# A change to a kernel

A Trainium2 kernel in Tile. Each change is traced through the code before it is run; then its result is given, and at the end why.

## The inputs

From the reference program:

~~~python
kernel_name = 'mk_conv_attn_hybrid_d2_conv_nchw256_68f6f3'
~~~

The reference program's inputs, by name, type and shape:

~~~text
x: float32 [2, 256, 64, 64]
L0_conv_W_in: float32 [256, 512]
L0_conv_conv_w: float32 [256, 4]
L0_conv_conv_b: float32 [256]
L0_conv_W_x: float32 [256, 48]
L0_conv_W_dt: float32 [16, 256]
L0_conv_b_dt: float32 [256]
L0_conv_A_log: float32 [256, 16]
L0_conv_D: float32 [256]
L0_conv_W_out: float32 [256, 256]
L1_attn_ln_gamma: float32 [256]
L1_attn_ln_beta: float32 [256]
L1_attn_f_in_proj_w: float32 [1024, 256]
L1_attn_f_conv_w: float32 [512, 1, 4]
L1_attn_f_conv_b: float32 [512]
L1_attn_f_x_proj_w: float32 [48, 512]
L1_attn_f_dt_proj_w: float32 [512, 16]
L1_attn_f_dt_proj_b: float32 [512]
L1_attn_f_A_log: float32 [512, 16]
L1_attn_f_D: float32 [512]
L1_attn_f_out_proj_w: float32 [256, 512]
L1_attn_b_in_proj_w: float32 [1024, 256]
L1_attn_b_conv_w: float32 [512, 1, 4]
L1_attn_b_conv_b: float32 [512]
L1_attn_b_x_proj_w: float32 [48, 512]
L1_attn_b_dt_proj_w: float32 [512, 16]
L1_attn_b_dt_proj_b: float32 [512]
L1_attn_b_A_log: float32 [512, 16]
L1_attn_b_D: float32 [512]
L1_attn_b_out_proj_w: float32 [256, 512]
L1_ffn_Wr: float32 [256, 8]
L1_ffn_br: float32 [8]
L1_ffn_W1: float32 [8, 256, 256]
L1_ffn_b1: float32 [8, 256]
L1_ffn_g1: float32 [8, 256]
L1_ffn_be1: float32 [8, 256]
L1_ffn_m1: float32 [8, 256]
L1_ffn_v1: float32 [8, 256]
L1_ffn_W2: float32 [8, 256, 256]
L1_ffn_b2: float32 [8, 256]
L1_ffn_g2: float32 [8, 256]
L1_ffn_be2: float32 [8, 256]
L1_ffn_m2: float32 [8, 256]
L1_ffn_v2: float32 [8, 256]
L1_ffn_Wo: float32 [8, 256, 256]
L1_ffn_bo: float32 [8, 256]
~~~

## The kernel

This version passes the check below.

~~~python
from contextlib import ExitStack
import concourse.bass as bass
import concourse.tile as tile
from concourse import mybir
from concourse.masks import make_identity
from concourse._compat import with_exitstack
F32 = mybir.dt.float32
AF = mybir.ActivationFunctionType
ALU = mybir.AluOpType
AX = mybir.AxisListType
P = 128
NB, C, L = 2, 256, 4096
KC = C // P
T = 512
NCH = L // T
NS = 16
DTR = 16
QN = NS // 2
TILES = [(r, col, (col - r) % 2) for r, col in ((0, 0), (1, 1), (0, 1), (1, 0))]
POOL_C = {0: 2, 2: 4, 3: 5, 5: 7}
POOL_AT = {0: "b3", 1: "c0 b4 b5", 3: "c2 b6", 4: "c3 b7", 6: "c5 b8 b9", 7: "b10"}
E = 8
V_CW, V_CB, V_DB, V_D, V_A = 0, 4, 5, 6, 7
NV = V_A + NS
M_B, M_G, M_BE, M_M, M_V = range(5)
class Scan:
    def __init__(self, params, w, din, batch, layer, flip):
        self.params, self.din, self.nj = params, din, din // P
        self.batch, self.layer, self.flip = batch, layer, flip
        self.w = w
    def cols(self, c):
        c = NCH - 1 - c if self.flip else c
        return slice(c * T, (c + 1) * T)
class Slots:
    def __init__(self):
        self.at = {}
    def put(self, slot, queue, fn):
        self.at.setdefault((slot, queue), []).append(fn)
    def run(self, slot, queue):
        for fn in self.at.pop((slot, queue), []):
            fn()
    def drain(self, upto):
        for slot in range(upto):
            for queue in ("sp", "pe", "act", "dve", "pool"):
                self.run(slot, queue)
@with_exitstack
def hybrid_kernel(ctx: ExitStack, tc: tile.TileContext, a: dict, out: bass.AP):
    nc = tc.nc
    PSUM = bass.MemoryType.PSUM
    DRAM = bass.MemoryType.DRAM
    const = ctx.enter_context(tc.tile_pool(name="const", bufs=1))
    drp = ctx.enter_context(tc.tile_pool(name="drp", bufs=1, space=DRAM))
    ident = const.tile([P, P], F32, name="ident")
    make_identity(nc, ident)
    mean_w = const.tile([P, P], F32, name="mean_w")
    nc.vector.memset(mean_w, 1.0 / C)
    one_col = const.tile([P, 1], F32, name="one_col")
    nc.vector.memset(one_col, 1.0)
    eps5 = const.tile([P, 1], F32, name="eps5")
    nc.vector.memset(eps5, 1e-5)
    eps10 = const.tile([P, 1], F32, name="eps10")
    nc.vector.memset(eps10, 1e-10)
    t_dram = [drp.tile([P, KC, L], F32, name=f"t_dram{b}") for b in range(NB)]
    n2_dram = [drp.tile([P, NCH, KC, T], F32, name=f"n2_dram{b}") for b in range(NB)]
    def rsqrt(dst, src, eps, scale=1.0):
        nc.scalar.activation(dst, src, AF.Ln, bias=eps, scale=scale)
        nc.scalar.activation(dst, dst, AF.Exp, scale=-0.5)
    def centred(pool, psp, x, tag):
        n = x.shape[2]
        ps = psp.tile([P, T], F32, tag="ps", name=f"mean_{tag}")
        for k in range(KC):
            nc.tensor.matmul(ps[:, :n], mean_w, x[:, k, :], start=(k == 0), stop=(k == KC - 1))
        cen = pool.tile([P, KC, T], F32, tag="cen", name=f"cen_{tag}")
        nc.vector.tensor_tensor(
            cen, x, ps.rearrange("p (o t) -> p o t", o=1).to_broadcast([P, KC, T]), ALU.subtract
        )
        sq = pool.tile([P, KC, T], F32, tag="sq", name=f"sq_{tag}")
        nc.scalar.activation(sq, cen, AF.Square)
        var = psp.tile([P, T], F32, tag="ps", name=f"var_{tag}")
        for k in range(KC):
            nc.tensor.matmul(var, mean_w, sq[:, k, :], start=(k == 0), stop=(k == KC - 1))
        return cen, sq, var
    def over_channels(t):
        return t.rearrange("p (o t) -> p o t", o=1).to_broadcast([P, KC, T])
    with ExitStack() as st:
        wp = st.enter_context(tc.tile_pool(name="wp", bufs=1))
        wk = st.enter_context(tc.tile_pool(name="wk", bufs=1))
        bcp = st.enter_context(tc.tile_pool(name="bcp", bufs=4))
        bcd = st.enter_context(tc.tile_pool(name="bcd", bufs=2, space=DRAM))
        bqp = st.enter_context(tc.tile_pool(name="bqp", bufs=6))
        ps_y = st.enter_context(tc.tile_pool(name="ps_y", bufs=1, space=PSUM))
        ps_d = st.enter_context(tc.tile_pool(name="ps_d", bufs=2, space=PSUM))
        psp = st.enter_context(tc.tile_pool(name="psp", bufs=2, space=PSUM))
        lngb = const.tile([P, 2, KC], F32, name="lngb")
        nc.sync.dma_start(lngb, a["ln_gb"])
        one_row = const.tile([P, 1], F32, name="one_row")
        nc.sync.dma_start(one_row, a["one_row"])
        half = const.tile([P, P], F32, name="half")
        nc.vector.tensor_scalar(half, ident, 0.5, None, ALU.mult)
        blk8 = const.tile([P, P // 8, 8], F32, name="blk8")
        g16 = const.tile([P, P // 8], F32, name="g16")
        nc.vector.tensor_reduce(g16, ident.rearrange("p (g k) -> p g k", k=8), AX.X, ALU.add)
        nc.vector.tensor_scalar(
            blk8, g16.rearrange("p (g o) -> p g o", o=1).to_broadcast([P, P // 8, 8]),
            1.0 / 8, None, ALU.mult,
        )
        blk8 = blk8.rearrange("p g k -> p (g k)")
        def load_weights(job, tag, sl):
            nj, w = job.nj, job.w
            def load():
                vec = wp.tile([P, nj, NV], F32, tag="vec", name=f"vec_{tag}", bufs=2)
                nc.sync.dma_start(vec, job.params["vec"])
                w["vec"] = vec
                w["in"] = wp.tile([P, KC, 2 * job.din], F32, tag="w_in", name=f"w_in_{tag}")
                nc.sync.dma_start(w["in"], job.params["W_in"].rearrange("(k p) n -> p k n", p=P))
                w["x"] = wp.tile([P, nj, P], F32, tag="w_x", name=f"w_x_{tag}")
                nc.sync.dma_start(w["x"], job.params["W_x"].rearrange("(j p) n -> p j n", p=P))
                w["dt"] = wp.tile([P, job.din], F32, tag="w_dt", name=f"w_dt_{tag}")
                nc.sync.dma_start(w["dt"], job.params["W_dt"])
                w["out"] = wp.tile([P, nj, C], F32, tag="w_out", name=f"w_out_{tag}", bufs=2)
                nc.sync.dma_start(
                    w["out"], job.params["W_out"].rearrange("(j p) n -> p j n", p=P)
                )
            def small():
                w["cb"] = wp.tile([P, nj], F32, tag="w_cb", name=f"w_cb_{tag}", bufs=2)
                nc.scalar.mul(w["cb"], w["vec"][:, :, V_CB], 0.5)
                w["a"] = wp.tile([P, nj, NS], F32, tag="w_a", name=f"w_a_{tag}", bufs=2)
                nc.scalar.activation(w["a"], w["vec"][:, :, V_A:], AF.Exp)
                nc.scalar.mul(w["a"], w["a"], -1.0)
                w["conv"] = wp.tile([P, nj, 4, P], F32, tag="w_conv", name=f"w_conv_{tag}")
                w["d"] = wp.tile([P, nj, P], F32, tag="w_d", name=f"w_d_{tag}", bufs=2)
            def diagonals(j):
                for k in range(4):
                    nc.scalar.mul(w["conv"][:, j, k, :], half, w["vec"][:, j, V_CW + k : V_CW + k + 1])
                nc.scalar.mul(w["d"][:, j, :], ident, w["vec"][:, j, V_D : V_D + 1])
            sl.put(0, "sp", load)
            sl.put(1, "act", small)
            for j in range(nj):
                sl.put(1 + j, "act", lambda j=j: diagonals(j))
        def start_job(job, tag):
            job.h = wp.tile([P, NS, job.nj], F32, tag="h_state", name=f"h_state_{tag}", bufs=2)
            job.xs = wk.tile([P, job.nj, T + 3], F32, tag="xs", name=f"xs_{tag}")
            nc.vector.memset(job.xs[:, :, 0:3], 0.0)
        def stats_of(b):
            st6 = wp.tile([P, KC, NCH, nc.vector.BN_STATS_DIM], F32, tag="st6", name=f"st6_{b}")
            return st6
        def group_norm(st6, jobs_of, tag):
            mv = wk.tile([P, KC, 2], F32, tag="mv", name=f"mv_{tag}")
            for k in range(KC):
                nc.vector.bn_aggr(mv[:, k, :], st6[:, k, :, :].rearrange("p c s -> p (c s)"))
            mean, var = mv[:, :, 0], mv[:, :, 1]
            ps = psp.tile([P, T], F32, tag="ps", name=f"gm_{tag}")
            nc.tensor.matmul(ps[:, :KC], blk8, mean, start=True, stop=True)
            dm = wk.tile([P, KC], F32, tag="dm", name=f"dm_{tag}")
            nc.vector.tensor_tensor(dm, mean, ps[:, :KC], ALU.subtract)
            nc.vector.tensor_tensor(dm, dm, dm, ALU.mult)
            nc.vector.tensor_tensor(dm, dm, var, ALU.add)
            ps2 = psp.tile([P, T], F32, tag="ps", name=f"gv_{tag}")
            nc.tensor.matmul(ps2[:, :KC], blk8, dm, start=True, stop=True)
            gs = wp.tile([P, KC], F32, tag="gn_s", name=f"gn_s_{tag}", bufs=2)
            rsqrt(gs, ps2[:, :KC], eps5)
            gb = wp.tile([P, KC], F32, tag="gn_b", name=f"gn_b_{tag}", bufs=2)
            nc.vector.scalar_tensor_tensor(gb, ps[:, :KC], -1.0, gs, ALU.mult, ALU.mult)
            jobs_of.gs, jobs_of.gb = gs, gb
        l0 = dict(W_in=a["l0_W_in"], W_x=a["l0_W_x"], W_dt=a["l0_W_dt"], W_out=a["l0_W_out"], vec=a["l0_vec"])
        lf, lb = (
            {k: a[f"{d}_{k}"] for k in ("W_in", "W_x", "W_dt", "W_out", "vec")} for d in "fb"
        )
        kinds = [(l0, {}, 256, 0, False), (lf, {}, 512, 1, False), (lb, {}, 512, 1, True)]
        jobs = [Scan(p, w, d, b, layer, flip) for p, w, d, layer, flip in kinds for b in range(NB)]
        steps = [(job, c) for job in jobs for c in range(NCH)]
        cks = [{} for _ in steps]
        tags = [f"{n}_{c}" for n in range(len(jobs)) for c in range(NCH)]
        def norm(i, s0, sl):
            (job, c), ck, tag = steps[i], cks[i], tags[i]
            s = job.cols(c)
            b = job.batch
            def alloc():
                ck["nx"] = wk.tile([P, KC, T], F32, tag="nx", name=f"nx_{tag}", bufs=2)
            if job.flip:
                def load():
                    alloc()
                    nc.sync.dma_start(ck["nx"], n2_dram[b][:, NCH - 1 - c, :, :])
                sl.put(s0, "sp", load)
                return
            def load_x():
                alloc()
                ck["x"] = wk.tile([P, KC, T], F32, tag="x", name=f"x_{tag}")
                src = t_dram[b] if job.layer else a["x"][b].rearrange("(k p) l -> p k l", p=P)
                nc.sync.dma_start(ck["x"], src[:, :, s])
            sl.put(max(s0 - 4, 0), "sp", load_x)
            if job.layer == 0:
                def scale():
                    for k in range(KC):
                        nc.scalar.activation(
                            ck["nx"][:, k, :], ck["x"][:, k, :], AF.Identity,
                            bias=job.gb[:, k : k + 1], scale=job.gs[:, k : k + 1],
                        )
                sl.put(s0, "act", scale)
                return
            def mean():
                ck["ps"] = psp.tile([P, T], F32, tag="ps", name=f"mean_{tag}")
                for k in range(KC):
                    nc.tensor.matmul(
                        ck["ps"], mean_w, ck["x"][:, k, :], start=(k == 0), stop=(k == KC - 1)
                    )
            def centre():
                ck["cen"] = wk.tile([P, KC, T], F32, tag="cen", name=f"cen_{tag}")
                nc.vector.tensor_tensor(ck["cen"], ck["x"], over_channels(ck["ps"]), ALU.subtract)
            def square():
                ck["n1"] = wk.tile([P, KC, T], F32, tag="n1", name=f"n1_{tag}")
                nc.scalar.activation(ck["n1"], ck["cen"], AF.Square)
            def variance():
                ck["var"] = psp.tile([P, T], F32, tag="ps", name=f"var_{tag}")
                for k in range(KC):
                    nc.tensor.matmul(
                        ck["var"], mean_w, ck["n1"][:, k, :], start=(k == 0), stop=(k == KC - 1)
                    )
            def roots():
                ck["r1"] = psp.tile([P, T], F32, tag="ps", name=f"r1_{tag}")
                rsqrt(ck["r1"], ck["var"], eps5)
                rsqrt(ck["var"], ck["var"], eps10, scale=1.0 + 1e-5)
            def divide():
                nc.vector.tensor_tensor(ck["n1"], ck["cen"], over_channels(ck["r1"]), ALU.mult)
                nc.vector.tensor_tensor(ck["cen"], ck["cen"], over_channels(ck["var"]), ALU.mult)
            def add():
                nc.gpsimd.tensor_tensor(ck["x"], ck["x"], ck["n1"], ALU.add)
            def affine():
                for k in range(KC):
                    nc.scalar.activation(
                        ck["nx"][:, k, :], ck["cen"][:, k, :], AF.Identity,
                        bias=lngb[:, 1, k : k + 1], scale=lngb[:, 0, k : k + 1],
                    )
            def store():
                nc.sync.dma_start(n2_dram[b][:, c, :, :], ck["nx"])
                nc.sync.dma_start(t_dram[b][:, :, s], ck["x"])
            for d, queue, fn in (
                (0, "pe", mean), (1, "dve", centre), (2, "act", square), (3, "pe", variance),
                (4, "act", roots), (5, "dve", divide), (6, "pool", add), (6, "act", affine),
                (7, "sp", store),
            ):
                sl.put(s0 + d, queue, fn)
        def in_proj(job, ck, m, name):
            ps = psp.tile([P, T], F32, tag="ps", name=name)
            for k in range(KC):
                rhs = ck["nx"][:, k, ::-1] if job.flip else ck["nx"][:, k, :]
                nc.tensor.matmul(
                    ps, job.w["in"][:, k, m * P : (m + 1) * P], rhs,
                    start=(k == 0), stop=(k == KC - 1),
                )
            return ps
        def pair_tile(ck, key, j, tag, bufs):
            if j % 2 == 0:
                ck[key, j // 2] = wk.tile([P, 2, T], F32, tag=key, name=f"{key}_{tag}_{j}", bufs=bufs)
            return ck[key, j // 2][:, j % 2, :]
        def prepare(i, s0, sl, rate=1):
            (job, c), ck, tag = steps[i], cks[i], tags[i]
            nj, w = job.nj, job.w
            def xs(j):
                ps = {}
                def pe():
                    ps[0] = in_proj(job, ck, j, f"xs_{tag}_{j}")
                def act():
                    if j == 0 and c:
                        nc.scalar.copy(job.xs[:, :, 0:3], job.xs[:, :, T : T + 3])
                    nc.scalar.copy(job.xs[:, j, 3:], ps[0])
                return pe, act, None
            def conv(j):
                v = {}
                def pe():
                    v["ps"] = psp.tile([P, T], F32, tag="ps", name=f"conv_{tag}_{j}")
                    for k in range(4):
                        nc.tensor.matmul(
                            v["ps"], w["conv"][:, j, k, :], job.xs[:, j, k : k + T],
                            start=(k == 0), stop=(k == 3),
                        )
                def act():
                    if j == 0:
                        nc.scalar.preload_act_table_set("exp_and_others")
                    v["th"] = wk.tile([P, T], F32, tag="th", name=f"thx_{tag}_{j}", bufs=3)
                    nc.scalar.activation(v["th"], v["ps"], AF.Tanh, bias=w["cb"][:, j : j + 1])
                    nc.scalar.activation(v["th"], v["th"], AF.Identity, bias=one_col)
                def dve():
                    xc = pair_tile(ck, "xc", j, tag, 3)
                    nc.vector.scalar_tensor_tensor(
                        xc, v["ps"], w["cb"][:, j : j + 1], v["th"], ALU.add, ALU.mult
                    )
                return pe, act, dve
            def x_proj():
                v = {}
                def pe():
                    v["ps"] = psp.tile([P, T], F32, tag="ps", name=f"dbc_{tag}")
                    for j in range(nj):
                        nc.tensor.matmul(
                            v["ps"], w["x"][:, j, :], ck["xc", j // 2][:, j % 2, :],
                            start=(j == 0), stop=(j == nj - 1),
                        )
                def act():
                    ck["dbc"] = wk.tile([P, T], F32, tag="dbc", name=f"dbc_{tag}")
                    nc.scalar.activation(ck["dbc"], v["ps"], AF.Identity, bias=one_row)
                    ck["bc"] = bcd.tile([2, NS, T], F32, tag="bc", name=f"bcd_{tag}")
                    nc.sync.dma_start(
                        ck["bc"].rearrange("h s t -> (h s) t"), ck["dbc"][DTR + 1 : DTR + 1 + 2 * NS, :]
                    )
                return pe, act, None
            def softplus(j):
                v = {}
                def pe():
                    v["ps"] = psp.tile([P, T], F32, tag="ps", name=f"dt_{tag}_{j}")
                    nc.tensor.matmul(
                        v["ps"], w["dt"][:, j * P : (j + 1) * P], ck["dbc"], start=True, stop=True
                    )
                def act():
                    if j == 0:
                        nc.scalar.preload_act_table_set("natural_log_exp_and_others")
                    v["th"] = wk.tile([P, T], F32, tag="th", name=f"sp_{tag}_{j}", bufs=3)
                    nc.scalar.activation(v["th"], v["ps"], AF.Abs)
                    nc.scalar.activation(v["th"], v["th"], AF.Exp, scale=-1.0)
                    nc.scalar.activation(v["th"], v["th"], AF.Ln, bias=one_col)
                def dve():
                    dt = pair_tile(ck, "dt", j, tag, 3)
                    nc.vector.scalar_tensor_tensor(dt, v["ps"], 0.0, v["th"], ALU.max, ALU.add)
                    if j % 2:
                        ck["dt_done", j // 2] = True
                return pe, act, dve
            def gate(j):
                v = {}
                def pe():
                    v["ps"] = in_proj(job, ck, nj + j, f"z_{tag}_{j}")
                def act():
                    if j == 0:
                        nc.scalar.preload_act_table_set("exp_and_others")
                    v["th"] = wk.tile([P, T], F32, tag="th", name=f"thz_{tag}_{j}", bufs=3)
                    nc.scalar.activation(v["th"], v["ps"], AF.Tanh, scale=0.5)
                def dve():
                    sz = pair_tile(ck, "sz", j, tag, 4)
                    nc.vector.scalar_tensor_tensor(sz, v["th"], 1.0, v["ps"], ALU.add, ALU.mult)
                return pe, act, dve
            def put(s, fns):
                for d, queue, fn in zip(range(3), ("pe", "act", "dve"), fns):
                    if fn is not None:
                        sl.put(s + d, queue, fn)
            if c == 0:
                if "in" not in w:
                    load_weights(job, tag, sl)
                    s0 = max(s0, 4)
                sl.put(s0, "act", lambda: start_job(job, tag))
            if nj == 2 or rate == 2:
                order = [f(j) for f in (xs, conv) for j in range(nj)]
            else:
                order = [xs(0), xs(1), conv(0), xs(2), conv(1), xs(3), conv(2), conv(3)]
            for n, fns in enumerate(order):
                put(s0 + n // rate, fns)
            s0 += len(order) // rate
            put(s0 + 2, x_proj())
            s0 += 4
            for j in range(nj):
                put(s0 + j // rate, softplus(j))
            s0 += nj // rate
            if i + 1 < len(steps):
                norm(i + 1, s0, sl)
                s0 += 6 if steps[i + 1][0].layer and not steps[i + 1][0].flip else 1
            for j in range(nj):
                put(s0 + j, gate(j))
            return s0 + nj + 2
        quads = [
            (i, jp, n) for i, (job, _) in enumerate(steps) for jp in range(job.nj // 2) for n in range(QN)
        ]
        nq = len(quads)
        bq, bt, ct, da, y = {}, {}, {}, {}, {}
        loads, wanted = ([], []), []
        def load_bc(g, h, store):
            i, _, n = quads[g]
            t = bcp.tile([P, 2, T], F32, tag=f"bc{h}", name=f"bc{h}_{g}")
            nc.sync.dma_start(t, cks[i]["bc"][h, 2 * n : 2 * n + 2, :].partition_broadcast(P))
            store[g] = t
        def want(h, *gs):
            loads[h].extend(g for g in gs if g < nq)
        def flush():
            for h in range(2):
                while loads[h] and "bc" in cks[quads[loads[h][0]][0]]:
                    load_bc(loads[h].pop(0), h, ct if h else bt)
        def want_b(*gs):
            wanted.extend(g for g in gs if g < nq)
            while wanted and wanted[0] in bt and ("dt_done", quads[wanted[0]][1]) in cks[quads[wanted[0]][0]]:
                emit_b(wanted.pop(0))
        def emit_b(g):
            i, jp, n = quads[g]
            ck = cks[i]
            if n == 0:
                ck["xdt", jp] = wk.tile([P, 2, T], F32, tag="xdt", name=f"xdt_{g}", bufs=2)
                nc.gpsimd.tensor_tensor(ck["xdt", jp], ck["dt", jp], ck["xc", jp], ALU.mult)
            bq[g] = bqp.tile([P, 2, 2, T], F32, tag="bq", name=f"bq_{g}")
            nc.gpsimd.tensor_tensor(
                bq[g],
                ck["xdt", jp].rearrange("p (o j) t -> p o j t", o=1).to_broadcast([P, 2, 2, T]),
                bt.pop(g).rearrange("p s (o t) -> p s o t", o=1).to_broadcast([P, 2, 2, T]),
                ALU.mult,
            )
        def emit_decay(g, s):
            if g >= nq or ("dt_done", quads[g][1]) not in cks[quads[g][0]]:
                return
            i, jp, n = quads[g]
            da[g, s] = ps_d.tile([P, 2, T], F32, tag="da", name=f"da_{g}_{s}")
            for j in range(2):
                nc.scalar.activation(
                    da[g, s][:, j, :], cks[i]["dt", jp][:, j, :], AF.Exp,
                    scale=steps[i][0].w["a"][:, 2 * jp + j, 2 * n + s : 2 * n + s + 1],
                )
        def emit_scan(g, s, j):
            i, jp, n = quads[g]
            job, c = steps[i]
            d = da[g, s]
            b = bq[g][:, s, j, :]
            nc.vector.tensor_tensor_scan(
                b if n in POOL_C else d[:, j, :], d[:, j, :], b,
                job.h[:, 2 * n + s, 2 * jp + j : 2 * jp + j + 1] if c else 0.0,
                ALU.mult, ALU.add,
            )
        def emit_times_c(g, s):
            i, jp, n = quads[g]
            job, _ = steps[i]
            d = da.pop((g, s))
            nc.vector.tensor_tensor(
                bq[g][:, s, :, :], d, ct[g][:, s : s + 1, :].to_broadcast([P, 2, T]), ALU.mult
            )
            nc.vector.tensor_copy(job.h[:, 2 * n + s, 2 * jp : 2 * jp + 2], d[:, :, T - 1])
        def emit_carry(g):
            i, jp, n = quads[g]
            job, _ = steps[i]
            nc.scalar.copy(
                job.h[:, 2 * n : 2 * n + 2, 2 * jp : 2 * jp + 2], bq[g][:, :, :, T - 1]
            )
        def emit_times_c_quad(g):
            nc.gpsimd.tensor_tensor(
                bq[g], bq[g],
                ct[g].rearrange("p s (o t) -> p s o t", o=1).to_broadcast([P, 2, 2, T]), ALU.mult,
            )
        def emit_sum(g, ss):
            i, jp, n = quads[g]
            for s in ss:
                for r, col, j in TILES:
                    rows, out_ = slice(64 * r, 64 * r + 64), slice(64 * col, 64 * col + 64)
                    nc.tensor.matmul(
                        y[i, jp][out_, r, :], ident[rows, rows], bq[g][rows, s, j, :],
                        start=False, stop=(n == QN - 1 and s == 1),
                    )
        def emit_skip(i, jp):
            job, _ = steps[i]
            y[i, jp] = ps_y.tile([P, 2, T], F32, tag="y", name=f"y_{i}_{jp}")
            for r, col, j in TILES:
                rows, out_ = slice(64 * r, 64 * r + 64), slice(64 * col, 64 * col + 64)
                nc.tensor.matmul(
                    y[i, jp][out_, r, :], job.w["d"][rows, 2 * jp + j, rows],
                    cks[i]["xc", jp][rows, j, :], start=True, stop=False,
                )
        def emit_gate(i, jp):
            sz = cks[i]["sz", jp]
            nc.vector.scalar_tensor_tensor(sz, y.pop((i, jp)), 0.5, sz, ALU.mult, ALU.mult)
        def finish(i, s0, sl):
            (job, c), ck, tag = steps[i], cks[i], tags[i]
            s, b = job.cols(c), job.batch
            v = {}
            def load():
                v["x"] = wk.tile([P, KC, T], F32, tag="xr", name=f"xr_{tag}")
                src = t_dram[b] if job.layer else a["x"][b].rearrange("(k p) l -> p k l", p=P)
                nc.sync.dma_start(v["x"], src[:, :, s])
            def project(m):
                v[m] = psp.tile([P, T], F32, tag="ps", name=f"o_{tag}_{m}")
                for j in range(job.nj):
                    nc.tensor.matmul(
                        v[m], job.w["out"][:, j, m * P : (m + 1) * P], ck["sz", j // 2][:, j % 2, :],
                        start=(j == 0), stop=(j == job.nj - 1),
                    )
            def add(m):
                x = v["x"][:, m, :]
                x = x[:, ::-1] if job.flip else x
                nc.vector.tensor_tensor(x, v[m], x, ALU.add)
            sl.put(max(s0 - 3, 0), "sp", load)
            for m in range(KC):
                sl.put(s0 + m, "pe", lambda m=m: project(m))
                sl.put(s0 + m + 2, "dve", lambda m=m: add(m))
            sl.put(s0 + KC + 2, "sp", lambda: nc.sync.dma_start(t_dram[b][:, :, s], v["x"]))
        st6 = stats_of(0)
        for q in range(4):
            t = bqp.tile([P, KC, 2, T], F32, tag="bq", name=f"gx_{q}")
            nc.sync.dma_start(
                t, a["x"][0].rearrange("(k p) (q l) -> p q k l", p=P, q=4)[:, q].rearrange("p k (h t) -> p k h t", h=2)
            )
            for k in range(KC):
                for h in range(2):
                    nc.vector.bn_stats(st6[:, k, 2 * q + h, :], t[:, k, h, :])
        group_norm(st6, jobs[0], "0")
        sl = Slots()
        norm(0, 4, sl)
        sl.drain(20)
        sl = Slots()
        end = prepare(0, 0, sl)
        sl.drain(end + 8)
        want(0, 0, 1, 2)
        want(1, 0, 1)
        want(0, 3, 4, 5)
        flush()
        want_b(0, 1, 2)
        emit_decay(0, 0)
        last = None
        st6 = None
        for i, (job, c) in enumerate(steps):
            sl = Slots()
            np_ = job.nj // 2
            wide = job.nj == 4
            if i:
                finish(i - 1, 3 if wide else 5, sl)
            if i + 1 < len(steps):
                prepare(i + 1, 4 if wide else 0, sl, 1 if wide or steps[i + 1][0].nj == 2 else 2)
            if i < 4:
                def chunk_stats(k, c=c):
                    v = {}
                    def load():
                        v["x"] = wk.tile([P, KC, T], F32, tag="cen", name=f"xst_{c}_{k}")
                        nc.sync.dma_start(
                            v["x"],
                            a["x"][1].rearrange("(k p) l -> p k l", p=P)[:, :, (2 * c + k) * T : (2 * c + k + 1) * T],
                        )
                    def stat():
                        for kk in range(KC):
                            nc.vector.bn_stats(st6[:, kk, 2 * c + k, :], v["x"][:, kk, :])
                    return load, stat
                if i == 0:
                    st6 = stats_of(1)
                for k in range(2):
                    load, stat = chunk_stats(k)
                    sl.put(4 + 6 * k, "sp", load)
                    sl.put(7 + 6 * k, "dve", stat)
            if i == 5:
                sl.put(10, "dve", lambda: group_norm(st6, jobs[1], "1"))
            g0 = quads.index((i, 0, 0))
            for q in range(np_ * QN):
                g = g0 + q
                _, jp, n = quads[g]
                for s in range(2):
                    slot = 2 * q + s
                    first = slot % (2 * QN)
                    sl.run(slot, "sp")
                    flush()
                    if first == 2 and last is not None:
                        emit_gate(*last)
                        last = None
                    if first == 3:
                        emit_skip(i, jp)
                    sl.run(slot, "pe")
                    if s == 0:
                        if g and (n - 1) % QN not in POOL_C:
                            emit_sum(g - 1, (1,))
                        for m, due in POOL_C.items():
                            if due == n:
                                emit_sum(g - n + m, (0, 1))
                    elif n not in POOL_C:
                        emit_sum(g, (0,))
                    if first == 0 and g:
                        pi, pjp, _ = quads[g - 1]
                        last = (pi, pjp)
                    if s == 0 and n - 1 in POOL_C:
                        emit_carry(g - 1)
                    if s == 0:
                        emit_decay(g, 1)
                    else:
                        emit_decay(g + 1, 0)
                    sl.run(slot, "act")
                    if s == 0:
                        for what in POOL_AT.get(n, "").split():
                            m = g - n + int(what[1:])
                            if what[0] == "c":
                                emit_times_c_quad(m)
                            else:
                                want(0, m + 3)
                                flush()
                                want_b(m)
                    else:
                        want(1, g + 2)
                        flush()
                    sl.run(slot, "pool")
                    emit_scan(g, s, 0)
                    sl.run(slot, "dve")
                    emit_scan(g, s, 1)
                    if n not in POOL_C:
                        emit_times_c(g, s)
            if sl.at:
                sl.drain(64)
                flush()
                want_b()
                if (g + 1, 0) not in da:
                    emit_decay(g + 1, 0)
        g = nq - 1
        emit_sum(g, (1,))
        i = len(steps) - 1
        emit_gate(i, steps[i][0].nj // 2 - 1)
        sl = Slots()
        finish(i, 0, sl)
        sl.drain(10)
    with ExitStack() as st:
        mw = st.enter_context(tc.tile_pool(name="mw", bufs=1))
        mk = st.enter_context(tc.tile_pool(name="mk", bufs=2))
        ps_o = st.enter_context(tc.tile_pool(name="ps_o", bufs=1, space=PSUM))
        psp = st.enter_context(tc.tile_pool(name="psm", bufs=4, space=PSUM))
        wr = mw.tile([P, KC, E], F32, name="wr")
        nc.sync.dma_start(wr, a["Wr"].rearrange("(k p) e -> p k e", p=P))
        br = mw.tile([1, E], F32, name="br")
        nc.sync.dma_start(br, a["br"])
        bn = mw.tile([P, 2, 5, E, KC], F32, name="bn")
        nc.sync.dma_start(bn, a["bn"])
        bo = mw.tile([E, C], F32, name="bo")
        nc.sync.dma_start(bo, a["bo"])
        we = {}
        for e in range(E):
            for name in ("W1", "W2", "Wo"):
                we[name, e] = mw.tile([P, KC, C], F32, name=f"{name}_{e}")
                nc.sync.dma_start(we[name, e], a[name][e].rearrange("(k p) n -> p k n", p=P))
        nc.vector.tensor_scalar(wr, wr, 1.0 / NB, None, ALU.mult)
        ones_row = mw.tile([1, P], F32, name="ones_row")
        nc.vector.memset(ones_row, 1.0)
        sel = mw.tile([E, E, P], F32, name="sel")
        nc.vector.tensor_copy(
            sel, ident[:E, :E].rearrange("p (e o) -> p e o", o=1).to_broadcast([E, E, P])
        )
        eps3 = mw.tile([P, 1], F32, name="eps3")
        nc.vector.memset(eps3, 1e-3)
        sc = mw.tile([P, 2, E, KC], F32, name="sc")
        of = mw.tile([P, 2, E, KC], F32, name="of")
        rsqrt(sc, bn[:, :, M_V], eps3)
        nc.vector.tensor_tensor(sc, sc, bn[:, :, M_G], ALU.mult)
        nc.vector.tensor_tensor(of, bn[:, :, M_B], bn[:, :, M_M], ALU.subtract)
        nc.vector.tensor_tensor(of, of, sc, ALU.mult)
        nc.vector.tensor_tensor(of, of, bn[:, :, M_BE], ALU.add)
        def tokens(i):
            s = slice(i * T, (i + 1) * T)
            xs, ns = [], []
            for b in range(NB):
                x = mk.tile([P, KC, T], F32, tag="x", name=f"x_{i}{b}", bufs=4)
                nc.sync.dma_start(x, t_dram[b][:, :, s])
                cen, _, var = centred(mk, psp, x, f"m{i}{b}")
                r = mk.tile([P, T], F32, tag="r", name=f"r_{i}{b}")
                rsqrt(r, var, eps5)
                n = mk.tile([P, KC, T], F32, tag="n", name=f"n_{i}{b}", bufs=4)
                nc.vector.tensor_tensor(n, cen, over_channels(r), ALU.mult)
                xs.append(x)
                ns.append(n)
            return xs, ns
        def route(i, ns):
            q = T // P
            ps = psp.tile([P, q, E], F32, tag="ps", name=f"lg_{i}")
            for t in range(q):
                nc.tensor.matmul(ps[:, t, :], ones_row, br, start=True, stop=False)
                for b in range(NB):
                    for k in range(KC):
                        nc.tensor.matmul(
                            ps[:, t, :], ns[b][:, k, t * P : (t + 1) * P], wr[:, k, :],
                            start=False, stop=(b == NB - 1 and k == KC - 1),
                        )
            mx = mk.tile([P, q], F32, tag="mx", name=f"mx_{i}")
            nc.vector.tensor_reduce(mx, ps, AX.X, ALU.max)
            w = mk.tile([P, q, E], F32, tag="w", name=f"w_{i}")
            wide = [P, q, E]
            nc.vector.tensor_tensor(
                w, ps, mx.rearrange("p (q o) -> p q o", o=1).to_broadcast(wide), ALU.subtract
            )
            nc.scalar.activation(w, w, AF.Exp)
            sm = mk.tile([P, q], F32, tag="sm", name=f"sm_{i}")
            nc.vector.tensor_reduce(sm, w, AX.X, ALU.add)
            nc.vector.reciprocal(sm, sm)
            nc.vector.tensor_tensor(
                w, w, sm.rearrange("p (q o) -> p q o", o=1).to_broadcast(wide), ALU.mult
            )
            pt = psp.tile([P, T], F32, tag="ps", name=f"wt_{i}")
            for t in range(q):
                nc.tensor.transpose(pt[:E, t * P : (t + 1) * P], w[:, t, :], ident)
            wt = mk.tile([E, T], F32, tag="wt", name=f"wts_{i}")
            nc.scalar.copy(wt, pt[:E, :])
            return wt
        def layer(x, w, l, e, tag):
            h = mk.tile([P, KC, T], F32, tag=f"h{l}", name=f"h{l}_{tag}")
            for m in range(KC):
                ps = psp.tile([P, T], F32, tag="ps", name=f"hp{l}_{tag}_{m}")
                for k in range(KC):
                    nc.tensor.matmul(
                        ps, w[:, k, m * P : (m + 1) * P], x[:, k, :],
                        start=(k == 0), stop=(k == KC - 1),
                    )
                nc.scalar.activation(
                    h[:, m, :], ps, AF.Relu,
                    bias=of[:, l, e, m : m + 1], scale=sc[:, l, e, m : m + 1],
                )
            return h
        def prepare(i):
            xs, ns = tokens(i)
            return xs, ns, route(i, ns)
        ready = prepare(0)
        for i in range(NCH):
            xs, ns, wt = ready
            y = ps_o.tile([P, NB, KC, T], F32, tag="y", name=f"ym_{i}")
            for b in range(NB):
                for m in range(KC):
                    nc.tensor.matmul(
                        y[:, b, m, :], bo[:, m * P : (m + 1) * P], wt, start=True, stop=False
                    )
            for e in range(E):
                wps = psp.tile([P, T], F32, tag="ps", name=f"wb_{i}_{e}")
                nc.tensor.matmul(wps, sel[:, e, :], wt, start=True, stop=True)
                wb = mk.tile([P, T], F32, tag="wb", name=f"wbs_{i}_{e}")
                nc.vector.tensor_copy(wb, wps)
                h1 = [layer(ns[b], we["W1", e], 0, e, f"{i}_{e}_{b}") for b in range(NB)]
                h2 = [layer(h1[b], we["W2", e], 1, e, f"{i}_{e}_{b}") for b in range(NB)]
                for b in range(NB):
                    nc.vector.tensor_tensor(h2[b], h2[b], over_channels(wb), ALU.mult)
                    for m in range(KC):
                        for k in range(KC):
                            nc.tensor.matmul(
                                y[:, b, m, :], we["Wo", e][:, k, m * P : (m + 1) * P], h2[b][:, k, :],
                                start=False, stop=(e == E - 1 and k == KC - 1),
                            )
                if e == E // 2 and i + 1 < NCH:
                    ready = prepare(i + 1)
            for b in range(NB):
                o = mk.tile([P, KC, T], F32, tag="o", name=f"o_{i}{b}")
                nc.vector.tensor_tensor(o, y[:, b], xs[b], ALU.add)
                nc.sync.dma_start(
                    out[b].rearrange("(k p) l -> p k l", p=P)[:, :, i * T : (i + 1) * T], o
                )
def kernel(**inputs):
    import numpy as np
    import concourse.bacc as bacc
    from concourse.bass_utils import run_bass_kernel_spmd
    g = {k: np.asarray(v) for k, v in inputs.items()}
    def parts(v):
        v = v.reshape(-1, P, *v.shape[1:])
        return np.ascontiguousarray(np.swapaxes(v, 0, 1))
    def vec(conv_w, conv_b, dt_b, D, A_log):
        cols = [conv_w.reshape(-1, 4), conv_b[:, None], dt_b[:, None], D[:, None], A_log]
        return parts(np.concatenate(cols, axis=1))
    def x_cols(w):
        o = np.zeros((w.shape[0], P), w.dtype)
        o[:, :DTR] = w[:, :DTR]
        o[:, DTR + 1 : DTR + 1 + 2 * NS] = w[:, DTR:]
        return o
    def dt_rows(w, b):
        o = np.zeros((P, w.shape[1]), w.dtype)
        o[:DTR] = w
        o[DTR] = b
        return o
    arrays = {"x": g["x"].reshape(NB, C, L)}
    def summed(din):
        o = np.empty(din, np.int64)
        for jp in range(din // (2 * P)):
            for r, col, j in TILES:
                at, of = (2 * jp + r) * P + 64 * col, (2 * jp + j) * P + 64 * r
                o[at : at + 64] = np.arange(of, of + 64)
        return o
    def z_last(w):
        din = w.shape[1] // 2
        return np.concatenate([w[:, :din], w[:, din:][:, summed(din)]], axis=1)
    arrays["one_row"] = np.zeros((P, 1), np.float32)
    arrays["one_row"][DTR] = 1.0
    l0 = {k[8:]: v for k, v in g.items() if k.startswith("L0_conv_")}
    arrays["l0_W_in"] = z_last(l0["W_in"])
    arrays["l0_W_out"] = l0["W_out"][summed(l0["W_out"].shape[0])]
    arrays["l0_W_x"] = x_cols(l0["W_x"])
    arrays["l0_W_dt"] = dt_rows(l0["W_dt"], l0["b_dt"])
    arrays["l0_vec"] = vec(l0["conv_w"], l0["conv_b"], l0["b_dt"], l0["D"], l0["A_log"])
    for d in "fb":
        l1 = {k[10:]: v for k, v in g.items() if k.startswith(f"L1_attn_{d}_")}
        arrays[f"{d}_W_in"] = z_last(l1["in_proj_w"].T)
        arrays[f"{d}_W_x"] = x_cols(l1["x_proj_w"].T)
        arrays[f"{d}_W_dt"] = dt_rows(l1["dt_proj_w"].T, l1["dt_proj_b"])
        arrays[f"{d}_W_out"] = l1["out_proj_w"].T[summed(l1["out_proj_w"].shape[1])]
        arrays[f"{d}_vec"] = vec(l1["conv_w"], l1["conv_b"], l1["dt_proj_b"], l1["D"], l1["A_log"])
    arrays["ln_gb"] = np.stack(
        [parts(g["L1_attn_ln_gamma"]), parts(g["L1_attn_ln_beta"])], axis=1
    )
    ffn = {k[7:]: v for k, v in g.items() if k.startswith("L1_ffn_")}
    for k in ("Wr", "W1", "W2", "Wo", "bo"):
        arrays[k] = ffn[k]
    arrays["br"] = ffn["br"].reshape(1, E)
    bn = np.stack([np.stack([ffn[f"{n}{l}"] for n in ("b", "g", "be", "m", "v")]) for l in (1, 2)])
    arrays["bn"] = bn.reshape(2, 5, E, KC, P).transpose(4, 0, 1, 2, 3)
    arrays = {f"in_{k}": np.ascontiguousarray(v) for k, v in arrays.items()}
    nc = bacc.Bacc("TRN2", target_bir_lowering=False, num_devices=1)
    aps = {
        k[3:]: nc.dram_tensor(k, v.shape, mybir.dt.from_np(v.dtype), kind="ExternalInput").ap()
        for k, v in arrays.items()
    }
    out = nc.dram_tensor("out_0", (NB, C, L), F32, kind="ExternalOutput").ap()
    with tile.TileContext(nc) as tc:
        hybrid_kernel(tc, aps, out)
    r = run_bass_kernel_spmd(nc, [arrays], core_ids=[0])
    return r.results[0]["out_0"].reshape(g["x"].shape)
~~~

## The check

Each version is built for the chip and then run in the instruction-level simulator with its race detector on. The run must end, and the outputs must be finite and agree with the reference within bounds. A version can fail by a data race, a semaphore race, a deadlock, NaN or inf, wrong values, a read of memory that it has not written, or a refusal by the build. The simulator fills memory that was never written with NaN and refuses most reads of bytes that still belong to an earlier tile. Tile gives a tile its slot at its first write; tiles of one tag take their slots in the order in which the code first writes them, while other ready work may be reordered; a deadlock over slots is found when the kernel is built. The race detector takes semaphore waits and drains, with what follows from them, as order. Queue order serves between TensorE's matmuls and transposes, except in the row-tile case below; on another engine it does not order a compute instruction's write after an earlier compute instruction's read, whatever the distance. It also counts as data races, when nothing orders them, two engines on one PSUM bank and 32-partition quadrant, reads included; two matmuls from different row tiles of one tiling mode into one bank and quadrant; and two Pool instructions in which different Q7 cores both read or both write the same 16 partitions, the cores being counted from each operand's start partition. A wait on an engine's compute instruction covers its earlier compute instructions. Most reads of SBUF or PSUM bytes last written under another tensor's name are refused, padding included.

## Change 1, to the kernel above

~~~diff
--- before.py
+++ after.py
@@ -60,6 +60,19 @@
     nc.vector.memset(eps5, 1e-5)
     eps10 = const.tile([P, 1], F32, name="eps10")
     nc.vector.memset(eps10, 1e-10)
+    tail = {}
+    traced = [0]
+    def in_order():
+        ins = nc.cur_bb.bb.instructions
+        for x in ins[traced[0] :]:
+            if x.engine in tail:
+                tc.add_manual_dep(
+                    x, tail[x.engine],
+                    mybir.DependencyInfo(mybir.DependencyClass.NoSync, mybir.DependencyReason.DATA),
+                    reason="in_order",
+                )
+            tail[x.engine] = x.name
+        traced[0] = len(ins)
     t_dram = [drp.tile([P, KC, L], F32, name=f"t_dram{b}") for b in range(NB)]
     n2_dram = [drp.tile([P, NCH, KC, T], F32, name=f"n2_dram{b}") for b in range(NB)]
     def rsqrt(dst, src, eps, scale=1.0):
@@ -503,6 +516,7 @@
         flush()
         want_b(0, 1, 2)
         emit_decay(0, 0)
+        in_order()
         last = None
         st6 = None
         for i, (job, c) in enumerate(steps):
@@ -585,6 +599,7 @@
                     emit_scan(g, s, 1)
                     if n not in POOL_C:
                         emit_times_c(g, s)
+            in_order()
             if sl.at:
                 sl.drain(64)
                 flush()
~~~

### Trace

1. The diff, hunk by hunk.
   - Hunk 1 adds `tail`, `traced` and `in_order()`. This walks `nc.cur_bb.bb.instructions` from `traced[0]`, gives each instruction a NoSync edge to the last one traced on its engine, and updates the tail. No tile, bank, tag or operand changes.
   - Hunk 2 calls it after the warm-up, behind `emit_decay(0, 0)`.
   - Hunk 3 calls it at the end of each step's `q` loop, before `if sl.at:`. A step's drained work therefore joins the chain at the next call.

2. Meaning of the edge. `tc.add_manual_dep(x, tail[x.engine], ...)` makes `x` follow the previously traced instruction of its engine. Every engine, SP included, thus issues in trace order through the scan phase. NoSync adds no wait, and the tile-tracked dependencies are still made from the accesses. No operand is new, so engine legality and written bytes are unchanged. What disappears is the freedom to reorder ready work. Question: does any first write need a slot whose release is traced later on an engine that is itself held behind that write?

3. Pool slots on `bq` (`bufs=6`), for a narrow step of 8 quads and 16 slots.
   - `b4 b5` at slot 2: quad 5 needs quad -1, whose second sum is at slot 0 of this step, earlier.
   - `b6` at slot 6 needs quad 0, summed at n=2 (slot 4) and carried at slot 2.
   - `b7` at slot 8 needs quad 1, summed at slots 3 and 4.
   - `b8 b9` at slot 12 need quads 2 and 3, due at slots 8 and 10.
   - `b10` at slot 14 needs quad 4, summed at slots 9 and 10.
   - `b3` of the next step needs quad 5, due at slot 14.

   All releases are traced before the write, so this tag closes.

4. `da` (`ps_d`, `bufs=2`). At slot t the decay for slot t+1 is traced, and it takes the slot of t-1, whose scan and, outside the Pool quads, times-C are already traced. `bc1`: `want(1, g + 2)` needs quad g-2 finished. For Pool quads 0, 2, 3, 5 the `c` entries come at n = 1, 3, 4, 6, each before n = 2, 4, 5, 7. Both close.

5. `ps` (`psp`, `bufs=2`) in an ordinary middle narrow step, with i>0 and c not 0 for the prepared step. The first-write order on PE is xs0 (slot 0), xs1 (1), conv0 (2), conv1 (3), o0 (5), o1 (6), dbc (6), dt0 (8), dt1 (9), z0 (11), z1 (12). Their last readers are ACT 1, ACT 2, DVE 4, DVE 5, DVE 7, DVE 8, ACT 7, DVE 10, DVE 11, DVE 13, DVE 14.
   - dbc at slot 6 needs o0, released by `add(0)` on DVE at slot 7, traced later. Does that DVE work depend on PE work behind dbc? Up to slot 7, DVE runs scans of quad 3, whose `bq` was made at slot 0 and whose decay comes from slots 5 and 6. `xr` was loaded at slot 2. None needs later PE work. PE stalls and then resumes.
   - dt0 at slot 8 needs o1, released by DVE at slot 8. The scan ahead of it uses quad 4, made at slot 2. This also resumes.
   - z0 and z1 need dt0 and dt1, released at slots 10 and 11. They close.

6. Step i = 5 has an extra item: `if i == 5: sl.put(10, "dve", lambda: group_norm(st6, jobs[1], "1"))`. The step prepared is 6, with c = 6, nj = 2 and rate 1, so `s0` starts at 0. Four entries bring it to 4, `x_proj` is put at 6, `s0` becomes 8, and `softplus(0)`, `softplus(1)` go to 8 and 9. Through `zip(range(3), ("pe", "act", "dve"), fns)`, dt1's matmul is at slot 9, its ACT work at slot 10, and its DVE read `nc.vector.scalar_tensor_tensor(dt, v["ps"], 0.0, v["th"], ALU.max, ALU.add)` at slot 11. dt0's DVE read is at slot 10 and was put before `group_norm`, since `prepare` is called first.

7. `group_norm` traced inside slot 10's DVE turn:
   - PE `nc.tensor.matmul(ps[:, :KC], blk8, mean, ...)` first writes gm. The two slots hold dt0 and dt1; dt0 has just had its last read traced, so gm takes that slot.
   - DVE computes `dm`, reading gm.
   - PE `nc.tensor.matmul(ps2[:, :KC], blk8, dm, ...)` first writes gv. The slots now hold dt1 and gm.
   - ACT `rsqrt(gs, ps2[:, :KC], eps5)` reads gv.
   - DVE `nc.vector.scalar_tensor_tensor(gb, ps[:, :KC], -1.0, gs, ALU.mult, ALU.mult)` reads gm and `gs`.

8. Can gv get a slot? gm is released only after the `gb` instruction, which needs `gs`, which needs gv. That slot cannot serve. dt1 is released only after its DVE read at slot 11. That read is traced after `gb` (slot 10's dve turn, then `emit_scan(g, s, 1)`, times-C if any, then slot 11). Hunk 3's call after this `q` loop chains every DVE instruction of slots 10 and 11, so the dt1 read must follow `gb`. The circle is: gv's matmul waits for the dt1 read; the dt1 read follows `gb`; `gb` waits for `gs`; `gs` waits for gv's matmul.

9. Did the unmodified kernel have a way out? There the dt1 read could be scheduled on DVE ahead of `gb`, because its operands come from ACT work at slot 10 and do not need `group_norm`. Slot order is fixed only by first writes, and this is a reader releasing a slot. The new edge takes that exit away. The warm-up's `group_norm(st6, jobs[0], "0")` has no such occupant, since gm and gv are the first two `ps` tiles.

10. Data-race side: the edges remove no wait that the printed lines show, and values do not depend on order among independent work. Nothing there is met before the slot cycle.

11. Weighing: the cycle at step 5, slot 10 holds on every schedule that obeys the new edges, because both `ps` slots are pinned by instructions at or behind `gb`. Slot allocation happens at build time, so the forecast is that the build stops with a deadlock over the `ps` slots.

Verdict before the run: it deadlocks (chance of passing: 4 in 100).

### Result

The version deadlocked.

~~~text
DeadlockException: Deadlock detected!
Tile gv_1_2054 (needed by I-2055, InstMatmult from kernel.py::172) is waiting for a slot of tag 'ps' of pool 'psp' (bufs=2); all of that tag's slots are held by dt_0_6_1_2001, gm_1_2048.
Tile bc0_52_2090 (needed by I-2091, InstDMACopy from kernel.py::388) is waiting for a slot of tag 'bc0' of pool 'bcp' (bufs=4); all of that tag's slots are held by bc0_48_1967, bc0_49_1969, bc0_50_1991, bc0_51_2084.
If the tiles on a line above must be live at the same time, raise bufs= for their tag or give some of them another tag.
  line 807, in kernel: with tile.TileContext(nc) as tc:
~~~

## Trying a fix

Steps 6 to 8 already found it: `gv_1_2054` waits while `dt_0_6_1_2001` and `gm_1_2048` hold both `ps` slots, and hunk 3's chain puts dt's DVE read behind `gb`. `bc0_52_2090` waits in consequence. The repair must place `group_norm` after both gate tiles are read: slot 14.

~~~diff
--- before.py
+++ after.py
@@ -548,5 +548,5 @@
                     sl.put(7 + 6 * k, "dve", stat)
             if i == 5:
-                sl.put(10, "dve", lambda: group_norm(st6, jobs[1], "1"))
+                sl.put(14, "dve", lambda: group_norm(st6, jobs[1], "1"))
             g0 = quads.index((i, 0, 0))
             for q in range(np_ * QN):
~~~

At slot 14 the DVE reads of z0 and z1 are traced first, so gm and gv take two released `ps` slots. `gs` and `gb` are still ready for step 8's `scale`, traced in step 6. The risk lies in later steps that the run never reached: step 15 at rate 2 has `ps`, `th` and `bc0` writes ahead of their releases, but recounting finds each release free of the stalled write. That makes passing likely. Chance of passing: 84 in 100.

The patched version passed the check.

The run confirms that the scan phase, chained in trace order up to the last `in_order()` call, builds and passes in the simulator; the patched version was not run on a chip. The patch cures the fault and keeps every chain edge, giving up only `group_norm`'s place at slot 10. "The repair must place" is too strong: copying gm's mean to SBUF before gv's first write would also free a slot. The forecast's recount of step 15 agrees with the pass.

## Why change 1 failed

Rule: by the check, tiles of one tag take their slots in code order; a slot is free only after its holder's last use. A first write may wait for a reader traced later, but not when that reader's queue position lies behind something that needs the write. Before the change, no edge kept dt1's DVE read behind `gb`, so it could go ahead and free its slot.

On a chip. The build stops while the instructions are being ordered, so no program exists and nothing reaches a chip.

The trace in hindsight. Step 8 decided it, and it holds. The slot counts of steps 6 and 7 recount correctly.

Step 5 is false in "dt0 at slot 8 needs o1". When dbc has taken o0's slot, the holders are o1 and dbc. dbc's only reader is ACT at slot 7, and dt0 reads that copy, so dt0 can take dbc's slot. It is dt1 that needs o1's. The slip does not reach the finding.

Step 4 checked `bc1` but never `bc0`, the tag of the message's second line. The patched version's pass supports treating that line as a consequence, since no `bc0` line was changed. Step 9's answer, that the unmodified kernel had a way out, is supported by that kernel's pass. Step 10's claim of no race was not tested by the build that stopped; the patched version, with the same edges, passed with the race detector on.

To carry over. When a change pins each engine to trace order, check every helper that holds one tile of a tag until it has used another: with bufs=2, the last reader of the other slot's earlier tile must not be queued, on any engine, behind work that needs the helper's second tile.
